# A change to a kernel

A Trainium2 kernel in Tile for eight cores. Each change is traced through the code before it is run; then its result is given, and at the end why.

## The inputs

From the reference program:

~~~python
kernel_name = 'mk_conv_preact_d2_conv_nchw512_769f76'
~~~

The reference program's inputs, by name, type and shape, before any split over the cores:

~~~text
x: bfloat16 [2, 512, 64, 64]
L0_conv_dw_w: bfloat16 [512, 1, 3, 3]
L0_conv_dw_b: bfloat16 [512]
L0_conv_ln_g: bfloat16 [512]
L0_conv_ln_b: bfloat16 [512]
L0_conv_off_w: bfloat16 [512, 288]
L0_conv_off_b: bfloat16 [288]
L0_conv_mask_w: bfloat16 [512, 144]
L0_conv_mask_b: bfloat16 [144]
L0_conv_in_w: bfloat16 [512, 512]
L0_conv_in_b: bfloat16 [512]
L0_conv_out_w: bfloat16 [512, 512]
L0_conv_out_b: bfloat16 [512]
L1_conv_Wq: bfloat16 [64, 512]
L1_conv_Wk: bfloat16 [64, 512]
L1_conv_Wv: bfloat16 [512, 512]
L1_conv_align_w: bfloat16 [64]
L1_conv_Wfc: bfloat16 [512, 512]
L1_conv_bfc: bfloat16 [512]
L1_conv_gamma: bfloat16 [512]
L1_conv_beta: bfloat16 [512]
~~~

## The kernel

This version passes the check below. Parts that the changes do not touch are left out, as marked.

~~~python
import numpy as np
import concourse.bass as bass
from concourse import mybir
from concourse.kernels.custom_comms.operand import DstId, remote_transfer
from concourse.libnrt import PhysicalAddress, get_dma_mask_from_physical, logical_to_physical_core_id
BF = mybir.dt.bfloat16
F32 = mybir.dt.float32
I32 = mybir.dt.int32
AF = mybir.ActivationFunctionType
OP = mybir.AluOpType
AX = mybir.AxisListType
ALL = [list(range(8))]
NODE = 128
def input_shard_spec():
    return {"x": ("core_a", None, None, None)}
def _tables():
    t = np.zeros((8, 128, 16), np.float32)
    pos = np.zeros((8, 8, 128, 18), np.float32)
    p = np.arange(128)
    h, w = p // 64, p % 64
    for c in range(8):
        s = c % 4
# ... lines 23 to 38 left out
    return t, pos, cst
def _peer(arm, r):
    lg = arm.logical - arm.logical % 8 + r
    return logical_to_physical_core_id(lg, arm.node_id_4, trn_type="TRN2")
def _transfer(arm, r, mask, sem, src, dst):
    pa = PhysicalAddress.from_phys(_peer(arm, r))
    return remote_transfer(dst_ids=[DstId(rid=pa.rid, pnc=pa.pnc)], dma_engine_mask=mask,
                           remote_sem=sem.sem, src=src, dst=dst)
def _share(arm, peers, n):
    taken, masks = 0, []
    for r in peers:
        free = get_dma_mask_from_physical(arm.pa.phys, _peer(arm, r)) & ~taken
        mine = [e for e in range(16) if free >> e & 1][:n]
        assert len(mine) == n
        m = sum(1 << e for e in mine)
        taken |= m
        masks.append(m)
    return masks
def kernel(tc, ins, outs):
    nc = tc.nc
    V, S, G, T, Y = nc.vector, nc.scalar, nc.gpsimd, nc.tensor, nc.sync
# ... lines 60 to 67 left out
    offd = nc.dram_tensor("offd", [8, 128, 288], F32)
    mkd = nc.dram_tensor("mkd", [8, 128, 144], BF)
    xpfd = nc.dram_tensor("xpfd", [4096, 512], BF)
    ufd = nc.dram_tensor("ufd", [8, 128, 512], BF)
    def act(out, in_, f, **kw):
        return S.activation(out, in_, f, **kw)
    def tt(e, o, a, b, op):
        return e.tensor_tensor(o, a, b, op)
    def ts(e, o, a, s1, s2, op0, op1=None):
        if op1 is None:
            return e.tensor_scalar(o, a, s1, None, op0)
        return e.tensor_scalar(o, a, s1, s2, op0, op1)
    with tc.sbuf_pool(name="per", bufs=1) as per:
        cf = per.tile([128, 320], F32, name="cf")
        tb = per.tile([128, 16], F32, name="tb")
        x1 = per.tile([128, 4, 1024], BF, name="x1")
        ident = per.tile([128, 128], BF, name="ident")
        onesf = per.tile([128, 128], F32, name="onesf")
        onesb = per.tile([128, 128], BF, name="onesb")
        flg = per.tile([1, 2], F32, name="flg")
        pv = per.tile([128, 28], F32, name="pv")
        sc1 = per.tile([128, 4, 2], F32, name="sc1")
        sc2 = per.tile([128, 4, 2], F32, name="sc2")
        WqkT = per.tile([128, 4, 128], BF, name="WqkT")
        WfcT = per.tile([128, 4, 512], BF, name="WfcT")
        Wcm = per.tile([128, 4, 512], BF, name="Wcm")
        nhalf = per.tile([128, 4], F32, name="nhalf")
        aw = per.tile([64, 1], F32, name="aw")
        awb = per.tile([64, 1], BF, name="awb")
        def pvc(i, a):
            return pv[:, i * 4 + a:i * 4 + a + 1]
        def gn_exchange(st, w_ap, nm, pool, pspool, div16=True):
            al = pool.tile([128, 8, 8], F32, name="al" + nm)
            with tc.collective(replica_groups=ALL, shared_outs=[al[:]], sems=1) as cc:
                (rv,) = cc.sems
                cc.remote_dma_broadcast_einops(
                    al[:], st[:].rearrange("p a t -> p (a t)"), remote_sem=rv, repeat="R p f -> S p R f")
                cc.wait_inc(rv, 16, acquire=[al[:]])
            tmp = pool.tile([128, 8, 8], F32, name="tmp" + nm)
            av = al[:].rearrange("p r f -> p f r")
            tt(V, tmp[:], av, w_ap.unsqueeze(1).to_broadcast([128, 8, 8]), OP.mult)
            gs = pool.tile([128, 8], F32, name="gs" + nm)
            V.tensor_reduce(gs[:], tmp[:], AX.X, OP.add)
            res = pool.tile([128, 4, 2], F32, name="res" + nm)
            if div16:
                pg = pspool.tile([128, 512], F32, name="pg" + nm, tag="ps")
                T.matmul(pg[:, 0:8], cf[:, 128:256], gs[:], start=True, stop=True)
                V.tensor_copy(res[:].rearrange("p a t -> p (a t)"), pg[:, 0:8])
            else:
                V.tensor_copy(res[:].rearrange("p a t -> p (a t)"), gs[:])
            return res
        def rstd_of(o, res, eps, pool, nm):
            m2 = pool.tile([128, 4], F32, name="m2" + nm)
            tt(V, m2[:], res[:, :, 0], res[:, :, 0], OP.mult)
            tt(V, m2[:], res[:, :, 1], m2[:], OP.subtract)
            ts(V, m2[:], m2[:], 0.0, eps, OP.max, OP.add)
            tt(G, o, m2[:], nhalf[:], OP.pow)
        def chan_stats(st, agg):
            V.tensor_copy(st[:, :, 0], agg[:, :, 0])
            tt(V, st[:, :, 1], agg[:, :, 0], agg[:, :, 0], OP.mult)
            tt(V, st[:, :, 1], st[:, :, 1], agg[:, :, 1], OP.add)
        with tc.sbuf_pool(name="l0", bufs=1) as l0, tc.psum_pool(name="psA", bufs=4) as psA:
            def bank(nm, dt=F32, tag="ps"):
                return psA.tile([128, 512 if dt == F32 else 1024], dt, name=nm, tag=tag, bufs=4 if tag == "ps" else 2)
            X = [l0.tile([128, 12, 512], BF, name="X%d" % i) for i in range(5)]
            A = [l0.tile([128, 5, 80], BF, name="A%d" % j) for j in range(8)]
            PR = [l0.tile([128, 2560], BF, name="PR%d" % i) for i in range(4)]
            UT = l0.tile([128, 4, 1024], BF, name="UT")
            utf = UT[:].rearrange("p k t -> p (k t)")
            out_w = l0.tile([128, 4, 512], BF, name="out_w")
            xs = l0.tile([128, 4, 20, 64], BF, name="xs")
# ... lines 139 to 141 left out
            dww = l0.tile([128, 4, 9], BF, name="dww")
# ... lines 143 to 150 left out
            Y.dma_start(xs[:, :, 18:20], xv[:, :, bass.ds(bot_i, 2), :])
            in_raw = utf[:, 0:2048].rearrange("p (a n) -> p a n", a=4)
            owr = utf[:, 2048:3200].rearrange("p (a n) -> p a n", a=4)
            mwr = utf[:, 3200:3776].rearrange("p (a n) -> p a n", a=4)
            Y.dma_start(in_raw, ins["L0_conv_in_w"].rearrange("(a p) n -> p a n", p=128))
            pvr = l0.tile([28, 128], BF, name="pvr")
            names = ["L0_conv_dw_b", "L0_conv_ln_g", "L0_conv_ln_b", "L0_conv_out_b",
                     "L1_conv_bfc", "L1_conv_gamma", "L1_conv_beta"]
            in_bb = l0.tile([1, 512], BF, name="in_bb")
            S.dma_start(in_bb[:], ins["L0_conv_in_b"][:].unsqueeze(0))
            for i, n in enumerate(names):
                Y.dma_start(pvr[4 * i:4 * i + 4, :], ins[n].rearrange("(a p) -> a p", p=128))
            Y.dma_start(owr, ins["L0_conv_off_w"].rearrange("(a p) n -> p a n", p=128))
            Y.dma_start(mwr, ins["L0_conv_mask_w"].rearrange("(a p) n -> p a n", p=128))
            obr = l0.tile([1, 432], BF, name="obr")
            S.dma_start(obr[:, 0:288], ins["L0_conv_off_b"][:].unsqueeze(0))
            S.dma_start(obr[:, 288:432], ins["L0_conv_mask_b"][:].unsqueeze(0))
            S.dma_start(awb[:], ins["L1_conv_align_w"][:].unsqueeze(1), allow_slow_non_contiguous=True)
            ow = ins["L0_conv_out_w"].rearrange("(g k q) n -> q g k n", g=16, k=4, q=8)
            for q in range(8):
                Y.dma_start(out_w[q * 16:(q + 1) * 16, :, :], ow[q])
            bs = l0.tile([128, 4, 2, 6], F32, name="bs")
            agg = l0.tile([128, 4, 2], F32, name="agg")
            st = l0.tile([128, 4, 2], F32, name="st")
            G.memset(nhalf[:], -0.5)
            G.memset(onesf[:], 1.0)
            G.memset(onesb[:], 1.0)
            ones512 = l0.tile([128, 128], BF, name="ones512")
            G.memset(ones512[:], 1.0 / 512.0)
            for a in range(4):
                for i in range(2):
                    V.bn_stats(bs[:, a, i, :], xs[:, a, 2 + 8 * i:10 + 8 * i, :].rearrange("p h w -> p (h w)"))
                V.bn_aggr(agg[:, a, :], bs[:, a].rearrange("p i s -> p (i s)"))
            chan_stats(st, agg)
            res = gn_exchange(st, tb[:, 4:12], "g1", l0, psA)
            V.tensor_copy(ident[:], cf[:, 0:128])
            diag = [PR[a][:, 0:1152].rearrange("p (k n) -> p k n", k=9) for a in range(4)]
            dwf = l0.tile([128, 4, 9], F32, name="dwf")
            V.tensor_copy(dwf[:], dww[:])
            for a in range(4):
                for k in range(9):
                    ts(V, diag[a][:, k, :], ident[:], dwf[:, a, k:k + 1], None, OP.mult)
            in_w = l0.tile([128, 4, 512], BF, name="in_w")
            in_bp = l0.tile([1, 512], BF, name="in_bp")
            V.tensor_copy(in_bp[:].rearrange("p (c g) -> p c g", g=16), in_bb[:].rearrange("p (g c) -> p c g", g=16))
            for a in range(4):
                act(in_w[:, a, :].rearrange("p (c g) -> p c g", g=16),
                    in_raw[:, a, :].rearrange("p (g c) -> p c g", g=16), AF.Copy)
            pvt = bank("pvt", BF)
            T.transpose(pvt[:, 0:28], pvr[:], ident[0:28, 0:28])
            act(pv[:], pvt[:, 0:28], AF.Copy)
            rstd_of(sc1[:, :, 0], res, 1e-5, l0, "g1")
            tt(V, sc1[:, :, 1], res[:, :, 0], sc1[:, :, 0], OP.mult)
            ts(V, sc1[:, :, 1], sc1[:, :, 1], -1.0, None, OP.mult)
            scm = l0.tile([128, 2, 4, 2], F32, name="scm")
            for i in range(2):
                ts(V, scm[:, i], sc1[:], tb[:, 2 + i:3 + i], None, OP.mult)
            xnt = l0.tile([128, 4, 12, 2, 64], BF, name="xnt")
            for a in range(4):
                s_, b_ = sc1[:, a, 0:1], sc1[:, a, 1:2]
                ts(V, xnt[:, a, 2:12, 0, :], xs[:, a, 2:12, :], s_, b_, OP.mult, OP.add)
                ts(V, xnt[:, a, 0:10, 1, :], xs[:, a, 8:18, :], s_, b_, OP.mult, OP.add)
                ts(V, xnt[:, a, 0:2, 0, :], xs[:, a, 0:2, :], scm[:, 0, a, 0:1], scm[:, 0, a, 1:2], OP.mult, OP.add)
                ts(V, xnt[:, a, 10:12, 1, :], xs[:, a, 18:20, :], scm[:, 1, a, 0:1], scm[:, 1, a, 1:2], OP.mult, OP.add)
            wom = l0.tile([128, 4, 432], BF, name="wom")
            obp = l0.tile([1, 432], BF, name="obp")
# ... lines 217 to 225 left out
            neg1 = l0.tile([128, 1], F32, name="neg1")
            G.memset(neg1[:], -1.0)
            zrow = l0.tile([1, 400], BF, name="zrow")
            G.memset(zrow[:], 0.0)
            fl = l0.tile([128, 2], F32, name="fl")
            def conv(h_, tag, xc, rng):
                for a in rng:
                    pc = bank("pc", tag=tag)
                    pcv = pc[:].rearrange("p (j h w) -> p j h w", j=4, h=2)
                    taps = [(1, 1)] + [(ky, kx) for ky in range(3) for kx in range(3) if (ky, kx) != (1, 1)]
                    for n, (ky, kx) in enumerate(taps):
                        j0 = 4 * h_ + 1 + ky
                        o0, i0, w = max(0, 1 - kx), max(0, kx - 1), 64 - abs(kx - 1)
                        T.matmul(pcv[:, :, :, o0:o0 + w], diag[a][:, ky * 3 + kx, :],
                                 xnt[:, a, j0:j0 + 4, :, i0:i0 + w], start=(n == 0), stop=(n == 8))
                    act(xc[:, a, :], pc[:], AF.Identity, bias=pvc(0, a))
            def xproj(rng):
                for j in rng:
                    px_ = bank("pxp", tag="px")
                    for a in range(4):
                        T.matmul(px_[:], xnt[:, a, j].rearrange("p h w -> p (h w)"), in_w[:, a, :], start=(a == 0), stop=False)
                    T.matmul(px_[:], onesb[0:1, :], in_bp[:], start=False, stop=True)
                    m_ = tb[:, 0:1] if j < 2 else tb[:, 1:2] if j >= 10 else onesf[:, 0:1]
                    if j % 3:
                        ts(V, X[2][:, j, :], px_[:], m_, None, OP.mult)
                    else:
                        act(X[2][:, j, :], px_[:], AF.Copy, scale=m_)
                    if j % 4 == 3:
                        js = slice(j - 3, j + 1)
                        for i, d in ((0, -2), (1, -1), (3, 1), (4, 2)):
                            for h in range(2):
                                lo, n = h * 64, 64 - abs(d)
                                do, so = (lo - d, lo) if d < 0 else (lo, lo + d)
                                Y.dma_start(X[i][do:do + n, js, :], X[2][so:so + n, js, :])
            def weights(h_, xc):
                dum = l0.tile([1, 1], F32, name="dum", tag="dum")
                pm = bank("pm")
                for a in range(4):
                    T.matmul(pm[:], ones512[:], xc[:, a, :], start=(a == 0), stop=(a == 3))
                mn = l0.tile([128, 512], BF, name="mn", tag="mn")
                act(mn[:], pm[:], AF.Copy)
                tt(V, xc[:], xc[:], mn[:].unsqueeze(1).to_broadcast([128, 4, 512]), OP.subtract)
                sq = l0.tile([128, 4, 512], BF, name="sq", tag="xg", bufs=2)
                act(sq[:], xc[:], AF.Square)
                act(dum[:], onesf[0:1, 0:1], AF.Gelu)
                yield
                pq = bank("pq")
                for j in range(4):
                    for a in range(4):
                        T.matmul(pq[:, j:j + 1], sq[:, a, j * 128:(j + 1) * 128], ones512[:, 0:1],
                                 start=(j == 0 and a == 0), stop=(j == 3 and a == 3))
                vr = l0.tile([128, 4], F32, name="vr", tag="vr")
                ts(V, vr[:], pq[:, 0:4], 1e-5, None, OP.add)
                tt(G, vr[:], vr[:], nhalf[:], OP.pow)
                dg = l0.tile([128, 4, 128], BF, name="dg", tag="dg")
                for j in range(4):
                    ts(V, dg[:, j, :], ident[:], vr[:, j:j + 1], None, OP.mult)
                yield
                prs = bank("prs")
                T.matmul(prs[:], onesb[:], dg[:].rearrange("p j t -> p (j t)"), start=True, stop=True)
                rs = l0.tile([128, 512], BF, name="rs", tag="mn")
                act(rs[:], prs[:], AF.Copy)
                tt(V, xc[:], xc[:], rs[:].unsqueeze(1).to_broadcast([128, 4, 512]), OP.mult)
                xg = l0.tile([128, 4, 512], BF, name="xg", tag="xg", bufs=2)
                for a in range(4):
                    act(xg[:, a, :], xc[:, a, :], AF.Gelu, scale=pvc(1, a), bias=pvc(2, a))
                act(dum[:], onesf[0:1, 0:1], AF.Exp)
                yield
                of = l0.tile([128, 4, 432], F32, name="of", tag="of")
                for j in range(4):
                    po = bank("po")
                    for a in range(4):
                        T.matmul(po[:, 0:432], xg[:, a, j * 128:(j + 1) * 128], wom[:, a, :], start=(a == 0), stop=False)
                    T.matmul(po[:, 0:432], onesb[0:1, :], obp[:], start=False, stop=True)
                    act(of[:, j, :], po[:, 0:432], AF.Copy)
                lf = of[:, :, 288:432]
                l = lf.rearrange("p j (k g) -> p j k g", g=16)
                mx = l0.tile([128, 4, 16], F32, name="mx", tag="mx")
                tmx = l0.tile([128, 4, 4, 16], F32, name="tmx", tag="tmx")
                tf = tmx[:].rearrange("p j k g -> p j (k g)")
                def fold(op):
                    tt(V, tf, lf[:, :, 0:64], lf[:, :, 64:128], op)
                    tt(V, tf[:, :, 0:32], tf[:, :, 0:32], tf[:, :, 32:64], op)
                    tt(V, mx[:], tf[:, :, 0:16], tf[:, :, 16:32], op)
                    tt(V, mx[:], mx[:], lf[:, :, 128:144], op)
# ... lines 311 to 315 left out
                hm = l0.tile([128, 3, 4, 288], BF, name="hm", tag="hm")
                act(hm[:, 0], o, AF.Relu, scale=-1.0)
                act(hm[:, 2], o, AF.Relu)
                ab = l0.tile([128, 4, 288], BF, name="ab", tag="ab")
                act(ab[:], o, AF.Abs)
                act(hm[:, 1], ab[:], AF.Identity, scale=-1.0, bias=onesf[:, 0:1])
                fold(OP.add)
                V.reciprocal(mx[:], mx[:])
                mk = l0.tile([128, 4, 144], BF, name="mk", tag="mk")
# ... lines 325 to 327 left out
                my = l0.tile([128, 3, 4, 144], BF, name="my", tag="my")
                tt(V, my[:], mk[:].unsqueeze(1).to_broadcast([128, 3, 4, 144]), hm[:, :, :, 144:288], OP.mult)
                Bts = []
                for dy in range(3):
                    Bt = l0.tile([128, 3, 4, 144], BF, name="Bt%d" % dy, tag="Bt", bufs=3)
                    tt(V, Bt[:], my[:, dy].unsqueeze(1).to_broadcast([128, 3, 4, 144]), hm[:, :, :, 0:144], OP.mult)
                    Bts.append(Bt)
                jk = l0.tile([128, 4, 288], BF, name="jk", tag="jk")
                act(jk[:].rearrange("p j f -> p (j f)"), ab[:].rearrange("p j f -> p (j f)"), AF.Relu,
                    bias=neg1[:, 0:1], accum_out=fl[:, h_:h_ + 1])
                yield
                for j in range(4):
                    pa = bank("pa")
                    T.matmul(pa[:, 0:400], onesb[0:1, :], zrow[:], start=True, stop=False)
                    pav = pa[:, 0:400].rearrange("p (x f) -> p x f", x=5)
                    for dy in range(3):
                        for dx in range(3):
                            T.matmul(pav[:, dx:dx + 3, dy * 16:dy * 16 + 48], ident[:],
                                     Bts[dy][:, dx, j, :].rearrange("p (k f) -> p k f", k=3),
                                     start=False, stop=(dy == 2 and dx == 2))
                    act(A[4 * h_ + j][:].rearrange("p x f -> p (x f)"), pa[:, 0:400], AF.Copy)
            bs2 = l0.tile([128, 4, 8, 6], F32, name="bs2")
            def residual(jj):
                cs = slice(jj * 128, (jj + 1) * 128)
                for a2 in range(2):
                    pl = bank("pl", tag="px")
                    for u in range(2):
                        a = 2 * a2 + u
                        po_ = pl[:, u * 128:(u + 1) * 128]
                        T.matmul(po_, ident[:], xs[:, a, 2:18, :].rearrange("p (h j) w -> p j h w", h=2)[:, jj],
                                 start=(u == 0), stop=False)
                        for k in range(4):
                            T.matmul(po_, out_w[:, k, a * 128:(a + 1) * 128], UT[:, k, cs],
                                     start=False, stop=(u == 1 and k == 3))
                    for u in range(2):
                        a = 2 * a2 + u
                        act(x1[:, a, cs], pl[:, u * 128:(u + 1) * 128], AF.Identity, bias=pvc(3, a))
                        V.bn_stats(bs2[:, a, jj, :], x1[:, a, cs])
            pus = {}
            def sample(jj, rng=range(5)):
                if jj not in pus:
                    pus[jj] = bank("puT", tag="pp")
                pu = pus[jj]
                n = 20 * rng[0]
                for dx in rng:
                    pr = PR[(5 * jj + dx) % 4]
                    tt(V, pr[:].rearrange("p (y c g) -> p y c g", y=5, g=16),
                       X[dx][:, jj:jj + 5, :].rearrange("p y (c g) -> p y c g", g=16),
                       A[jj][:, dx, :].rearrange("p (y g) -> p y g", g=16).unsqueeze(2).to_broadcast([128, 5, 32, 16]),
                       OP.mult)
                    for dy in range(5):
                        for k in range(4):
                            n += 1
                            T.matmul(pu[:, k * 128:(k + 1) * 128], pr[:, dy * 512 + k * 128:dy * 512 + (k + 1) * 128], ident[:],
                                     start=(n == 1), stop=(n == 100))
                if rng[-1] == 4:
                    act(UT[:, :, jj * 128:(jj + 1) * 128], pu[:].rearrange("p (k t) -> p k t", k=4), AF.Copy)
                    residual(jj)
            xcs = [l0.tile([128, 4, 512], BF, name="xc%d" % h) for h in range(2)]
# ... lines 387 to 406 left out
            flm = l0.tile([128, 1], F32, name="flm")
            V.tensor_copy(aw[0:64], awb[:])
            aab = l0.tile([64, 1], F32, name="aab")
# ... lines 410 to 444 left out
            with tc.If(fv != 0):
                with tc.sbuf_pool(name="fb", bufs=1) as fb:
                    Xf = [t[:].rearrange("p j c -> p (j c)") for t in X]
                    W = Xf[0][:, 0:4096].bitcast(F32).rearrange("p (a b) -> p a b", b=64)
# ... lines 449 to 469 left out
                    og = fb.tile([128, 18], F32, name="og")
                    mo = fb.tile([128, 9], BF, name="mo")
                    mf = fb.tile([128, 9], F32, name="mf")
                    ps_ = fb.tile([128, 18], F32, name="ps_")
                    hx = fb.tile([128, 2, 64], F32, name="hx")
                    uo = fb.tile([128, 32], BF, name="uo")
# ... lines 476 to 521 left out
            st2 = l0.tile([128, 4, 2], F32, name="st2")
            ag2 = l0.tile([128, 4, 2], F32, name="ag2")
# ... lines 524 to 530 left out
        with tc.sbuf_pool(name="l1", bufs=1) as l1:
            b16 = l1.tile([128, 4], BF, name="b16")
            V.tensor_copy(b16[:], sc2[:, :, 1])
            WqkS = l1.tile([128, 4, 128], BF, name="WqkS")
            WfcS = l1.tile([128, 4, 512], BF, name="WfcS")
            WcmS = l1.tile([128, 4, 512], BF, name="WcmS")
# ... lines 537 to 540 left out
            for a in range(4):
                ts(V, WfcS[:, a, :], WfcT[:, a, :], sc2[:, a, 0:1], None, OP.mult)
            QK = l1.tile([128, 1024], BF, name="QK")
            QQ = l1.tile([128, 1024], BF, name="QQ")
            Klo = l1.tile([64, 512], BF, name="Klo")
            kr = l1.tile([128, 3, 512], BF, name="kr")
            Vo = [l1.tile([128, 4, 512], BF, name="Vo%d" % i) for i in range(2)]
            Vr = [l1.tile([128, 3, 4, 512], BF, name="Vr%d" % i) for i in range(2)]
            cvx = l1.tile([128, 4, 1024], F32, name="cvx")
            qkb = l1.tile([128, 1], F32, name="qkb")
            tbias = l1.tile([128, 4], F32, name="tbias")
            cv = l1.tile([128, 4, 1024], BF, name="cv")
            bs3 = l1.tile([128, 4, 2, 6], F32, name="bs3")
            dn = [l1.tile([128, 512], F32, name="dn%d" % i) for i in range(2)]
            mxb = l1.tile([128, 1024], F32, name="mxb")
            def vslot(t):
                return (t % 4) // 2, t % 2 + 2 * (t // 4)
            def kpair(s, t):
                c = slice(t * 128, (t + 1) * 128)
                if s == 0:
                    return Klo[:, c], QK[64:128, 512 + t * 128:512 + (t + 1) * 128]
                return kr[0:64, s - 1, c], kr[64:128, s - 1, c]
            def vtile(s, t, a):
                c = slice(a * 128, (a + 1) * 128)
                h, i = vslot(t)
                return Vo[h][:, i, c] if s == 0 else Vr[h][:, s - 1, i, c]
            order = [(0, t) for t in range(4)] + [(s, 2 * h + t) for h in range(2) for s in range(1, 4) for t in range(2)]
            TAIL = 4
            with tc.psum_pool(name="psU", bufs=1) as psU, tc.psum_pool(name="psS", bufs=2) as psS:
                nb = [0]
                def bq(nm):
                    nb[0] += 1
                    return psU.tile([128, 512], F32, name=nm, tag="acc%d" % (nb[0] % 4))
                def attention(guard):
                    steps = [(qc, i) for qc in range(2) for i in range(16)]
                    ps = {}
                    def scores(qc, i):
                        qs = slice(qc * 512, (qc + 1) * 512)
                        sp = psS.tile([128, 2, 512], F32, name="sp", tag="sp")
                        for u, k in enumerate(kpair(*order[i])):
                            T.matmul(sp[:, u, :], k, QQ[64 * u:64 * u + 64, qs], start=True, stop=True)
                        if guard:
                            for u in range(2):
                                tt(V, sp[:, u, :], sp[:, u, :], mxb[:, qs], OP.add)
                        P = l1.tile([128, 2, 512], BF, name="P", tag="P", bufs=TAIL + 2)
                        act(P[:].rearrange("p u t -> p (u t)"), sp[:].rearrange("p u t -> p (u t)"), AF.Exp)
                        for u in range(2):
                            if i + u == 0:
                                V.tensor_copy(dn[qc][:], P[:, u, :])
                            else:
                                tt(V, dn[qc][:], dn[qc][:], P[:, u, :], OP.add)
                        ps[qc, i] = P
                    def values(acc, qc, i, a):
                        s, t = order[i]
                        for u in range(2):
                            T.matmul(acc[a][:], vtile(s, t + 4 * u, a), ps[qc, i][:, u, :],
                                     start=(i + u == 0), stop=(i == 15 and u == 1))
                    def inverse(qc):
                        spd = psS.tile([128, 2, 512], F32, name="spd", tag="sp")
                        for j in range(4):
                            T.matmul(spd[:, 1, j:j + 1], dn[qc][:, j * 128:(j + 1) * 128], onesf[:, 0:1],
                                     start=(j == 0), stop=(j == 3))
                        rq = l1.tile([128, 4], F32, name="rq", tag="rq")
                        V.reciprocal(rq[:], spd[:, 1, 0:4])
                        dg = l1.tile([128, 512], F32, name="dg", tag="dg")
                        for j in range(4):
                            ts(V, dg[:, j * 128:(j + 1) * 128], cf[:, 0:128], rq[:, j:j + 1], None, OP.mult)
                        T.matmul(spd[:, 0, :], onesf[:], dg[:], start=True, stop=True)
                        rc = l1.tile([128, 512], F32, name="rc", tag="rc")
                        act(rc[:], spd[:, 0, :], AF.Copy)
                        return rc
                    def finish(num, rc, qc, a):
                        qs = slice(qc * 512, (qc + 1) * 512)
                        tp = l1.tile([128, 512], F32, name="tp", tag="tp", bufs=2)
                        tt(V, tp[:], num, rc[:], OP.mult)
                        tt(V, cv[:, a, qs], tp[:], cvx[:, a, qs], OP.add)
                        V.bn_stats(bs3[:, a, qc, :], cv[:, a, qs])
                    scores(*steps[0])
                    for n, (qc, i) in enumerate(steps):
                        if qc == 1 and i == 16 - TAIL:
                            break
                        if n + 1 < len(steps):
                            scores(*steps[n + 1])
                        if i == 0:
                            acc = [psU.tile([128, 512], F32, name="acc%d" % a) for a in range(4)]
                        for a in range(4):
                            values(acc, qc, i, a)
                        if i == 15:
                            raw = l1.tile([128, 4, 512], F32, name="raw")
# ... lines 630 to 669 left out
                with tc.collective(replica_groups=ALL, shared_outs=[kr[:], Vr[0][:], Vr[1][:]], sems=3, stream="kv") as cc:
                    for arm in tc.SwitchCoreId([mybir.EngineType.Pool], n=4 * NODE):
# ... lines 672 to 680 left out
                        for h in range(2):
                            cc.remote_dma_fused([
                                _transfer(arm, r, m, cc.sems[1 + h], Vo[h][:].rearrange("p j c -> p (j c)"),
                                          Vr[h][:, s].rearrange("p j c -> p (j c)"))
                                for r, m, s in zip(peers, masks, slot)])
                    cc.wait_inc(cc.sems[0], 30, acquire=[kr[:]])
                    cc.wait_inc(cc.sems[1], 15, acquire=[Vr[0][:]])
                    cc.wait_inc(cc.sems[2], 15, acquire=[Vr[1][:]])
                pt2 = bq("pt2")
                for o_ in range(4):
# ... lines 691 to 703 left out
                with tc.If(fa != 0):
                    with tc.sbuf_pool(name="fm", bufs=1) as fm:
                        for q in range(8):
                            mt = fm.tile([128, 8], F32, name="mt")
                            for c in range(8):
                                pz = bq("pz")
                                s_, u = c // 2, c % 2
                                if s_ == 0:
                                    kk = Klo[:] if u == 0 else QK[64:128, 512:1024]
                                else:
                                    kk = kr[64 * u:64 * u + 64, s_ - 1, :]
                                T.matmul(pz[:], QQ[64 * u:64 * u + 64, q * 128:(q + 1) * 128], kk, start=True, stop=True)
                                V.tensor_reduce(mt[:, c:c + 1], pz[:], AX.X, OP.max)
                            m1 = fm.tile([128, 1], F32, name="m1")
                            V.tensor_reduce(m1[:], mt[:], AX.X, OP.max)
                            mb = fm.tile([128, 128], F32, name="mb")
                            ts(V, mb[:], cf[:, 0:128], m1[:, 0:1], -1.0, OP.mult, OP.mult)
                            pz2 = bq("pz2")
                            T.matmul(pz2[:, 0:128], onesf[:], mb[:], start=True, stop=True)
                            V.tensor_copy(mxb[:, q * 128:(q + 1) * 128], pz2[:, 0:128])
                    attention(True)
            st3 = l1.tile([128, 4, 2], F32, name="st3")
            ag3 = l1.tile([128, 4, 2], F32, name="ag3")
            for a in range(4):
                V.bn_aggr(ag3[:, a, :], bs3[:, a].rearrange("p i s -> p (i s)"))
            chan_stats(st3, ag3)
            w8 = l1.tile([128, 8], F32, name="w8")
            V.memset(w8[:], 0.125)
            res3 = gn_exchange(st3, w8[:], "b", l1, None, div16=False)
            sc3 = l1.tile([128, 4, 2], F32, name="sc3")
            rstd_of(sc3[:, :, 0], res3, 1e-5, l1, "b")
            tt(V, sc3[:, :, 0], sc3[:, :, 0], pv[:, 20:24], OP.mult)
            tt(V, sc3[:, :, 1], res3[:, :, 0], sc3[:, :, 0], OP.mult)
            tt(V, sc3[:, :, 1], pv[:, 24:28], sc3[:, :, 1], OP.subtract)
            fin = [l1.tile([128, 1024], BF, name="fin%d" % a) for a in range(4)]
            ev = [l1.tile([128, 7, 1024], BF, name="ev%d" % a) for a in range(4)]
            ov = out.rearrange("b (a p) h w -> b a p (h w)", p=128)
            for a in range(4):
                t_ = l1.tile([128, 1024], BF, name="t_", tag="t_", bufs=2)
                act(t_[:], cv[:, a, :], AF.Relu, scale=sc3[:, a, 0:1], bias=sc3[:, a, 1:2])
                tt(V, fin[a][:].rearrange("p (h j w) -> p j h w", h=2, j=8),
                   t_[:].rearrange("p (j h w) -> p j h w", j=8, h=2),
                   x1[:, a, :].rearrange("p (j h w) -> p j h w", j=8, h=2), OP.add)
            with tc.collective(replica_groups=ALL, shared_outs=[t[:] for t in ev], sems=8, stream="fin") as cc:
                for arm in tc.SwitchCoreId([mybir.EngineType.Pool, mybir.EngineType.SP], n=4 * NODE):
                    me = arm.logical % 8
                    if me:
                        mask = get_dma_mask_from_physical(arm.pa.phys, _peer(arm, 0))
                        for a in range(4):
                            cc.remote_dma_fused([_transfer(arm, 0, mask, cc.sems[4 * (me // 4) + a], fin[a][:],
                                                           ev[a][:, me - 1, :])])
                    else:
                        cc.wait_entry_barrier(synchronizes=[t[:] for t in ev])
                        for b in range(2):
                            n = sum(bin(get_dma_mask_from_physical(_peer(arm, r), arm.pa.phys)).count("1")
                                    for r in range(4 * b, 4 * b + 4) if r)
                            for a in range(4):
                                cc.wait_inc(cc.sems[4 * b + a], n, acquire=[ev[a][:, 0:3, :] if b == 0 else ev[a][:, 3:7, :]])
                        for a in range(4):
                            Y.dma_start(ov[0, a, :, 0:1024], fin[a][:])
                            Y.dma_start(ov[0, a, :, 1024:4096], ev[a][:, 0:3, :].rearrange("p r t -> p (r t)"))
                        for a in range(4):
                            Y.dma_start(ov[1, a], ev[a][:, 3:7, :].rearrange("p r t -> p (r t)"))
~~~

## The check

Each version is built for the chip and then run in the instruction-level simulator with its race detector on. The run must end, and the outputs must be finite and agree with the reference within bounds. A version can fail by a data race, a semaphore race, a deadlock, NaN or inf, wrong values, a read of memory that it has not written, or a refusal by the build. The simulator fills memory that was never written with NaN and refuses most reads of bytes that still belong to an earlier tile. Tile gives a tile its slot at its first write; tiles of one tag take their slots in the order in which the code first writes them, while other ready work may be reordered; a deadlock over slots is found when the kernel is built. The race detector takes semaphore waits and drains, with what follows from them, as order. Queue order serves between TensorE's matmuls and transposes, except in the row-tile case below; on another engine it does not order a compute instruction's write after an earlier compute instruction's read, whatever the distance. It also counts as data races, when nothing orders them, two engines on one PSUM bank and 32-partition quadrant, reads included; two matmuls from different row tiles of one tiling mode into one bank and quadrant; and two Pool instructions in which different Q7 cores both read or both write the same 16 partitions, the cores being counted from each operand's start partition. A wait on an engine's compute instruction covers its earlier compute instructions. Most reads of SBUF or PSUM bytes last written under another tensor's name are refused, padding included.

## Change 1, to the kernel above

~~~diff
--- before.py
+++ after.py
@@ -160,15 +160,10 @@
             S.dma_start(in_bb[:], ins["L0_conv_in_b"][:].unsqueeze(0))
             for i, n in enumerate(names):
                 Y.dma_start(pvr[4 * i:4 * i + 4, :], ins[n].rearrange("(a p) -> a p", p=128))
-            Y.dma_start(owr, ins["L0_conv_off_w"].rearrange("(a p) n -> p a n", p=128))
-            Y.dma_start(mwr, ins["L0_conv_mask_w"].rearrange("(a p) n -> p a n", p=128))
             obr = l0.tile([1, 432], BF, name="obr")
             S.dma_start(obr[:, 0:288], ins["L0_conv_off_b"][:].unsqueeze(0))
             S.dma_start(obr[:, 288:432], ins["L0_conv_mask_b"][:].unsqueeze(0))
             S.dma_start(awb[:], ins["L1_conv_align_w"][:].unsqueeze(1), allow_slow_non_contiguous=True)
-            ow = ins["L0_conv_out_w"].rearrange("(g k q) n -> q g k n", g=16, k=4, q=8)
-            for q in range(8):
-                Y.dma_start(out_w[q * 16:(q + 1) * 16, :, :], ow[q])
             bs = l0.tile([128, 4, 2, 6], F32, name="bs")
             agg = l0.tile([128, 4, 2], F32, name="agg")
             st = l0.tile([128, 4, 2], F32, name="st")
@@ -183,7 +178,17 @@
                 V.bn_aggr(agg[:, a, :], bs[:, a].rearrange("p i s -> p (i s)"))
             chan_stats(st, agg)
             res = gn_exchange(st, tb[:, 4:12], "g1", l0, psA)
+            for t_ in (utf[:, 2048:2049], utf[:, 3200:3201], out_w[:, 0, 0:1]):
+                V.tensor_copy(t_, res[:, 0, 0:1])
+            Y.dma_start(owr, ins["L0_conv_off_w"].rearrange("(a p) n -> p a n", p=128))
+            Y.dma_start(mwr, ins["L0_conv_mask_w"].rearrange("(a p) n -> p a n", p=128))
+            ow = ins["L0_conv_out_w"].rearrange("(g k q) n -> q g k n", g=16, k=4, q=8)
+            for q in range(8):
+                Y.dma_start(out_w[q * 16:(q + 1) * 16, :, :], ow[q])
             V.tensor_copy(ident[:], cf[:, 0:128])
+            warm = bank("warm", tag="px")
+            for i in range(28):
+                T.matmul(warm[:], onesb[:], X[0][:, 0, :], start=(i == 0), stop=(i == 27))
             diag = [PR[a][:, 0:1152].rearrange("p (k n) -> p k n", k=9) for a in range(4)]
             dwf = l0.tile([128, 4, 9], F32, name="dwf")
             V.tensor_copy(dwf[:], dww[:])
@@ -196,6 +201,12 @@
             for a in range(4):
                 act(in_w[:, a, :].rearrange("p (c g) -> p c g", g=16),
                     in_raw[:, a, :].rearrange("p (g c) -> p c g", g=16), AF.Copy)
+            in_bm = l0.tile([128, 3, 512], BF, name="in_bm")
+            pib = bank("pib")
+            T.matmul(pib[:], onesb[0:1, :], in_bp[:], start=True, stop=True)
+            act(in_bm[:, 0, :], pib[:], AF.Copy)
+            for v in range(2):
+                act(in_bm[:, 1 + v, :], pib[:], AF.Copy, scale=tb[:, v:v + 1])
             pvt = bank("pvt", BF)
             T.transpose(pvt[:, 0:28], pvr[:], ident[0:28, 0:28])
             act(pv[:], pvt[:, 0:28], AF.Copy)
@@ -243,13 +254,12 @@
                 for j in rng:
                     px_ = bank("pxp", tag="px")
                     for a in range(4):
-                        T.matmul(px_[:], xnt[:, a, j].rearrange("p h w -> p (h w)"), in_w[:, a, :], start=(a == 0), stop=False)
-                    T.matmul(px_[:], onesb[0:1, :], in_bp[:], start=False, stop=True)
-                    m_ = tb[:, 0:1] if j < 2 else tb[:, 1:2] if j >= 10 else onesf[:, 0:1]
-                    if j % 3:
-                        ts(V, X[2][:, j, :], px_[:], m_, None, OP.mult)
+                        T.matmul(px_[:], xnt[:, a, j].rearrange("p h w -> p (h w)"), in_w[:, a, :], start=(a == 0), stop=(a == 3))
+                    if 2 <= j < 10:
+                        tt(V, X[2][:, j, :], px_[:], in_bm[:, 0, :], OP.add)
                     else:
-                        act(X[2][:, j, :], px_[:], AF.Copy, scale=m_)
+                        v = 0 if j < 2 else 1
+                        V.scalar_tensor_tensor(X[2][:, j, :], px_[:], tb[:, v:v + 1], in_bm[:, 1 + v, :], OP.mult, OP.add)
                     if j % 4 == 3:
                         js = slice(j - 3, j + 1)
                         for i, d in ((0, -2), (1, -1), (3, 1), (4, 2)):
@@ -267,7 +277,7 @@
                 tt(V, xc[:], xc[:], mn[:].unsqueeze(1).to_broadcast([128, 4, 512]), OP.subtract)
                 sq = l0.tile([128, 4, 512], BF, name="sq", tag="xg", bufs=2)
                 act(sq[:], xc[:], AF.Square)
-                act(dum[:], onesf[0:1, 0:1], AF.Gelu)
+                act(dum[:], sq[0:1, 3, 511:512], AF.Gelu)
                 yield
                 pq = bank("pq")
                 for j in range(4):
@@ -289,7 +299,7 @@
                 xg = l0.tile([128, 4, 512], BF, name="xg", tag="xg", bufs=2)
                 for a in range(4):
                     act(xg[:, a, :], xc[:, a, :], AF.Gelu, scale=pvc(1, a), bias=pvc(2, a))
-                act(dum[:], onesf[0:1, 0:1], AF.Exp)
+                act(dum[:], xg[0:1, 3, 511:512], AF.Exp)
                 yield
                 of = l0.tile([128, 4, 432], F32, name="of", tag="of")
                 for j in range(4):
@@ -332,8 +342,7 @@
                     Bt = l0.tile([128, 3, 4, 144], BF, name="Bt%d" % dy, tag="Bt", bufs=3)
                     tt(V, Bt[:], my[:, dy].unsqueeze(1).to_broadcast([128, 3, 4, 144]), hm[:, :, :, 0:144], OP.mult)
                     Bts.append(Bt)
-                jk = l0.tile([128, 4, 288], BF, name="jk", tag="jk")
-                act(jk[:].rearrange("p j f -> p (j f)"), ab[:].rearrange("p j f -> p (j f)"), AF.Relu,
+                act(ab[:].rearrange("p j f -> p (j f)"), ab[:].rearrange("p j f -> p (j f)"), AF.Relu,
                     bias=neg1[:, 0:1], accum_out=fl[:, h_:h_ + 1])
                 yield
                 for j in range(4):
@@ -368,18 +377,19 @@
                 if jj not in pus:
                     pus[jj] = bank("puT", tag="pp")
                 pu = pus[jj]
-                n = 20 * rng[0]
+                n = 16 * rng[0]
                 for dx in rng:
                     pr = PR[(5 * jj + dx) % 4]
                     tt(V, pr[:].rearrange("p (y c g) -> p y c g", y=5, g=16),
                        X[dx][:, jj:jj + 5, :].rearrange("p y (c g) -> p y c g", g=16),
                        A[jj][:, dx, :].rearrange("p (y g) -> p y g", g=16).unsqueeze(2).to_broadcast([128, 5, 32, 16]),
                        OP.mult)
-                    for dy in range(5):
+                    tt(G, pr[:, 0:512], pr[:, 0:512], pr[:, 512:1024], OP.add)
+                    for dy in (2, 3, 4, 0):
                         for k in range(4):
                             n += 1
                             T.matmul(pu[:, k * 128:(k + 1) * 128], pr[:, dy * 512 + k * 128:dy * 512 + (k + 1) * 128], ident[:],
-                                     start=(n == 1), stop=(n == 100))
+                                     start=(n == 1), stop=(n == 80))
                 if rng[-1] == 4:
                     act(UT[:, :, jj * 128:(jj + 1) * 128], pu[:].rearrange("p (k t) -> p k t", k=4), AF.Copy)
                     residual(jj)
@@ -550,8 +560,8 @@
             qkb = l1.tile([128, 1], F32, name="qkb")
             tbias = l1.tile([128, 4], F32, name="tbias")
             cv = l1.tile([128, 4, 1024], BF, name="cv")
-            bs3 = l1.tile([128, 4, 2, 6], F32, name="bs3")
-            dn = [l1.tile([128, 512], F32, name="dn%d" % i) for i in range(2)]
+            dn = [[l1.tile([128, 512], F32, name="dn%d%d" % (i, u)) for u in range(2)] for i in range(2)]
+            sums = l1.tile([128, 2, 2, 4], F32, name="sums")
             mxb = l1.tile([128, 1024], F32, name="mxb")
             def vslot(t):
                 return (t % 4) // 2, t % 2 + 2 * (t // 4)
@@ -565,7 +575,7 @@
                 h, i = vslot(t)
                 return Vo[h][:, i, c] if s == 0 else Vr[h][:, s - 1, i, c]
             order = [(0, t) for t in range(4)] + [(s, 2 * h + t) for h in range(2) for s in range(1, 4) for t in range(2)]
-            TAIL = 4
+            TAIL = 6
             with tc.psum_pool(name="psU", bufs=1) as psU, tc.psum_pool(name="psS", bufs=2) as psS:
                 nb = [0]
                 def bq(nm):
@@ -585,10 +595,11 @@
                         P = l1.tile([128, 2, 512], BF, name="P", tag="P", bufs=TAIL + 2)
                         act(P[:].rearrange("p u t -> p (u t)"), sp[:].rearrange("p u t -> p (u t)"), AF.Exp)
                         for u in range(2):
-                            if i + u == 0:
-                                V.tensor_copy(dn[qc][:], P[:, u, :])
+                            e = V if u == 0 else G
+                            if i == 0:
+                                e.tensor_copy(dn[qc][u][:], P[:, u, :])
                             else:
-                                tt(V, dn[qc][:], dn[qc][:], P[:, u, :], OP.add)
+                                tt(e, dn[qc][u][:], dn[qc][u][:], P[:, u, :], OP.add)
                         ps[qc, i] = P
                     def values(acc, qc, i, a):
                         s, t = order[i]
@@ -598,8 +609,9 @@
                     def inverse(qc):
                         spd = psS.tile([128, 2, 512], F32, name="spd", tag="sp")
                         for j in range(4):
-                            T.matmul(spd[:, 1, j:j + 1], dn[qc][:, j * 128:(j + 1) * 128], onesf[:, 0:1],
-                                     start=(j == 0), stop=(j == 3))
+                            for u in range(2):
+                                T.matmul(spd[:, 1, j:j + 1], dn[qc][u][:, j * 128:(j + 1) * 128], onesf[:, 0:1],
+                                         start=(j == 0 and u == 0), stop=(j == 3 and u == 1))
                         rq = l1.tile([128, 4], F32, name="rq", tag="rq")
                         V.reciprocal(rq[:], spd[:, 1, 0:4])
                         dg = l1.tile([128, 512], F32, name="dg", tag="dg")
@@ -614,7 +626,9 @@
                         tp = l1.tile([128, 512], F32, name="tp", tag="tp", bufs=2)
                         tt(V, tp[:], num, rc[:], OP.mult)
                         tt(V, cv[:, a, qs], tp[:], cvx[:, a, qs], OP.add)
-                        V.bn_stats(bs3[:, a, qc, :], cv[:, a, qs])
+                        jk = l1.tile([128, 512], BF, name="jk", tag="jk", bufs=2)
+                        act(jk[:], cv[:, a, qs], AF.Identity, accum_out=sums[:, qc, 0, a:a + 1])
+                        act(jk[:], cv[:, a, qs], AF.Square, accum_out=sums[:, qc, 1, a:a + 1])
                     scores(*steps[0])
                     for n, (qc, i) in enumerate(steps):
                         if qc == 1 and i == 16 - TAIL:
@@ -722,14 +736,16 @@
                             T.matmul(pz2[:, 0:128], onesf[:], mb[:], start=True, stop=True)
                             V.tensor_copy(mxb[:, q * 128:(q + 1) * 128], pz2[:, 0:128])
                     attention(True)
-            st3 = l1.tile([128, 4, 2], F32, name="st3")
-            ag3 = l1.tile([128, 4, 2], F32, name="ag3")
-            for a in range(4):
-                V.bn_aggr(ag3[:, a, :], bs3[:, a].rearrange("p i s -> p (i s)"))
-            chan_stats(st3, ag3)
-            w8 = l1.tile([128, 8], F32, name="w8")
-            V.memset(w8[:], 0.125)
-            res3 = gn_exchange(st3, w8[:], "b", l1, None, div16=False)
+            st3 = l1.tile([128, 2, 4], F32, name="st3")
+            tt(V, st3[:], sums[:, 0], sums[:, 1], OP.add)
+            al3 = l1.tile([128, 8, 8], F32, name="al3")
+            with tc.collective(replica_groups=ALL, shared_outs=[al3[:]], sems=1) as cc:
+                cc.remote_dma_broadcast_einops(
+                    al3[:], st3[:].rearrange("p t a -> p (t a)"), remote_sem=cc.sems[0], repeat="R p f -> S p R f")
+                cc.wait_inc(cc.sems[0], 16, acquire=[al3[:]])
+            res3 = l1.tile([128, 4, 2], F32, name="res3")
+            V.tensor_reduce(res3[:].rearrange("p a t -> p t a"), al3[:].rearrange("p r (t a) -> p t a r", t=2), AX.X, OP.add)
+            ts(V, res3[:], res3[:], 1.0 / 8192.0, None, OP.mult)
             sc3 = l1.tile([128, 4, 2], F32, name="sc3")
             rstd_of(sc3[:, :, 0], res3, 1e-5, l1, "b")
             tt(V, sc3[:, :, 0], sc3[:, :, 0], pv[:, 20:24], OP.mult)
@@ -745,7 +761,7 @@
                    t_[:].rearrange("p (j h w) -> p j h w", j=8, h=2),
                    x1[:, a, :].rearrange("p (j h w) -> p j h w", j=8, h=2), OP.add)
             with tc.collective(replica_groups=ALL, shared_outs=[t[:] for t in ev], sems=8, stream="fin") as cc:
-                for arm in tc.SwitchCoreId([mybir.EngineType.Pool, mybir.EngineType.SP], n=4 * NODE):
+                for arm in tc.SwitchCoreId([mybir.EngineType.Pool, mybir.EngineType.SP, mybir.EngineType.Activation], n=4 * NODE):
                     me = arm.logical % 8
                     if me:
                         mask = get_dma_mask_from_physical(arm.pa.phys, _peer(arm, 0))
@@ -761,6 +777,6 @@
                                 cc.wait_inc(cc.sems[4 * b + a], n, acquire=[ev[a][:, 0:3, :] if b == 0 else ev[a][:, 3:7, :]])
                         for a in range(4):
                             Y.dma_start(ov[0, a, :, 0:1024], fin[a][:])
+                        for a in range(4):
                             Y.dma_start(ov[0, a, :, 1024:4096], ev[a][:, 0:3, :].rearrange("p r t -> p (r t)"))
-                        for a in range(4):
-                            Y.dma_start(ov[1, a], ev[a][:, 3:7, :].rearrange("p r t -> p (r t)"))
+                            S.dma_start(ov[1, a], ev[a][:, 3:7, :].rearrange("p r t -> p (r t)"))
~~~

### Trace

1. The hunks in diff order.
- Startup loads: the `owr`, `mwr` and eight `out_w` DMAs move from before the first exchange to after it. Three one-column Vector writes precede them.
- `warm`: 28 matmuls into one `px` bank, reading `onesb` and `X[0][:, 0, :]`.
- `in_bm` [128, 3, 512] BF, filled from a new `ps` bank `pib`.
- `xproj`: the bias matmul goes; evacuation becomes `tt` or `scalar_tensor_tensor`.
- `weights`: the two `dum` activations read `sq` and `xg`; `jk` goes and the Relu writes `ab` in place.
- `sample`: GpSimd adds two slices of `pr`; 80 matmuls replace 100.
- Attention: `dn` splits into four tiles, `sums` replaces `bs3`, `TAIL` is 6, `P` has 8 buffers, and a new `jk` has two.
- Third statistics: raw sums are exchanged through `al3`.
- Final collective: Activation joins the switch and issues the `ov[1]` stores.

2. Moved loads. The new writes hit `utf` columns 2048 and 3200 and `out_w[:, 0, 0]`. `owr` is 2048:3200 (4·288) and `mwr` is 3200:3776 (4·144), so each marker sits inside bytes the following DMA rewrites. Could a late marker overwrite a weight? Each DMA overlaps its marker in the same tile, so the tracked write-after-write orders the DMA later. `in_raw` ends at 2048 and is untouched. `wom` is built after these loads in program order, and `out_w` is first read in `residual`. Closed.

3. Warm matmuls. `bank("warm", tag="px")` has shape [128, 512] F32, one bank; the tags are `ps` 4, `px` 2, `pp` 2, eight banks in all. i=0 starts, i=13 accumulates, i=27 stops. Nobody reads the bank, and the next `px` tile opens with `start=True`. Who writes `X[0][:, 0, :]` first? The shifted copies into `X[0]` come later and reach partitions 2:64 and 66:128 only. The sampled multiply reads all 128 partitions, so the border partitions must be filled elsewhere, and that line is not printed. Whether the fill precedes this read is undecided here; it is the open point of the hunk. `onesb` was set by GpSimd earlier.

4. Bias. `pib` gets ones-row times `in_bp`: K=1, N=512. `in_bm[:, 0]` is the bias, and 1 and 2 are the bias times `tb` columns 0 and 1. For j=0 the old result is m·(x+b) and the new one is x·m + b·m. At j=5, mask 1 gives x+b. At j=11, v=1 gives the column 1 mask. Does a Vector instruction take two PSUM tensors? No: `px_` is the only PSUM input and `in_bm` is in SBUF. The group now ends at a=3 with `stop`. Correct.

5. `dum` and `ab`. `sq[0:1, 3, 511:512]` is written by the preceding Square, and `xg` there by the a=3 Gelu. The result is never used. The in-place Relu reads and writes `ab` element for element; the printed reader `hm[:, 1]` comes earlier on the same engine and is a tracked dependency. `Bts` depend on `hm`, not `ab`. The accumulator still sums relu(|o|−1). Lines 325–327 are hidden but stand before the Relu, so any `ab` access there is also tracked in that order.

6. `sample`. For jj=0, dx=0: the Vector product fills 2560 columns, GpSimd writes slice 0 += slice 1, then dy = 2, 3, 4, 0. Slice 1 is consumed once through the add, so no term is lost. n runs 1..16; dx=2 gives 33..48; dx=4 gives 65..80, stop at 80. A partial range starting at 2 begins at n=32, consistent. Only n=1 starts, clearing the bank's bits; the k=1..3 columns find clear bits and overwrite. Can dy=0 read before GpSimd finishes? It overlaps the GpSimd output and is ordered. The add works in SBUF only, and one extra bf16 rounding of pair sums is small.

7. Denominators. At i=0, V copies P[:, 0] and G copies P[:, 1]; at i=7 and i=15 each adds to its own tile. No bytes are shared. `inverse` issues eight matmuls into `spd[:, 1]`: j=0,u=0 starts the bank, j=0,u=1 accumulates in column 0, j=1,u=0 finds a clear bit and overwrites, j=3,u=1 stops. The sum is the old one. The guarded rerun copies again at i=0.

8. `TAIL` 6. The loop breaks at qc=1, i=10, after `scores` for i=10 was issued at i=9. `order[10:16]` is exactly the six remote tiles of h=1. If the hidden tail keeps P for i=10..15, six are live against eight slots. Lines 630–669 are left out, so the tail itself is not traced.

9. Space, in bytes per partition, small tiles padded to 32. `per`: 20096. `l1` large: weights 9216, QK and QQ 4096, Klo 1024, kr 3072, Vo 8192, Vr 24576, cvx 16384, cv 8192, dn 8192, mxb 4096, P 16384, dg 2048, rc 2048, tp 4096, jk 2048, raw 8192, fin 8192, ev 57344, t_ 4096: 191488. Small: b16, qkb, tbias, rq, st3, res3, sc3, m2 at 32 each, sums 64, al3 256: 576. The sum is 212160. `fm` adds 576, giving 212736 against about 212,800. The margin is under 100 bytes before hidden tiles, so the printed part fits, and a refusal cannot be shown. `l0` printed tiles sum to roughly 190 KB, plus 20 KB of `per`, near 210 KB: `in_bm` adds 3072 and `jk` frees 2304, a net growth of 768.

10. Statistics. `finish` writes `sums[:, qc, 0, a]` and `[qc, 1, a]`: 2·2·4 columns, all written before the add. Both Activation writes go to `jk`, tracked. The sum over qc gives [t, a]; `al3` is viewed as p t a r and reduced over r=8 into `res3` as t, a. The divisor 8192 = 8 cores·1024. This gives mean and E[x²], what `rstd_of` expects. All F32.

11. Final stores. `S.dma_start` sits in an arm whose list now names Activation. The `wait_inc` calls for b=1 acquire `ev[a][:, 3:7]`, the bytes the `ov[1]` stores read, before the stores in program order. The Trainium skill's DMA page says completion, not queue placement, orders dependent DMAs; here the two stores have disjoint destinations and only read `ev`. Each a stores 1024 + 3072 = 4096 columns and 4096 columns.

12. Weighing. No traced hunk breaks arithmetic, groups or ordering. What remains are two points not decided on the page: the unprinted fill of `X[0]` (a read of unwritten memory if late) and the margin of under 100 bytes (a build refusal if hidden tiles exceed it). The riskiest new access is the warm read of `X[0][:, 0, :]`; its support is the need for a fill of all borders, not a printed line. The riskiest arithmetic change, the GpSimd pair add, is closed by `for dy in (2, 3, 4, 0)`. The forecast is a pass, with the build refusal as the first alternative.

Verdict before the run: it passes the check (chance of passing: 68 in 100).

### Result

The version was refused by the build.

~~~text
ValueError: Not enough space for pool "fb" with 0.84375 kb per partition, max_allocated=0 in MemoryType.SB. There was 0.25 kb per partition left
Pool allocated at kernel.py:456
~~~

## Trying a fix

Pool `fb` asks 0.84375 kb, or 864 bytes, where 0.25 kb is left. Its printed tiles make exactly that, padded to 32 bytes: `og` 96, `mo` 32, `mf` 64, `ps_` 96, `hx` 512, `uo` 64. `fb` opens while `per` and `l0` are live. The new line `in_bm = l0.tile([128, 3, 512], BF, name="in_bm")` adds 3072 bytes to `l0`; dropping `jk` returns 2304. The net growth of 768 turned 1024 free bytes into 256. Step 9 counts that growth but never adds `fb`. A repair must free at least 608 bytes. Two of the three rows of `in_bm` only hold the bias times a mask. Adding the plain bias and then masking the sum, for the four border rows, needs one row and frees 2048 bytes. The bias matmuls stay removed.

~~~diff
--- before.py
+++ after.py
@@ -202,10 +202,8 @@
                 act(in_w[:, a, :].rearrange("p (c g) -> p c g", g=16),
                     in_raw[:, a, :].rearrange("p (g c) -> p c g", g=16), AF.Copy)
-            in_bm = l0.tile([128, 3, 512], BF, name="in_bm")
+            in_bm = l0.tile([128, 512], BF, name="in_bm")
             pib = bank("pib")
             T.matmul(pib[:], onesb[0:1, :], in_bp[:], start=True, stop=True)
-            act(in_bm[:, 0, :], pib[:], AF.Copy)
-            for v in range(2):
-                act(in_bm[:, 1 + v, :], pib[:], AF.Copy, scale=tb[:, v:v + 1])
+            act(in_bm[:], pib[:], AF.Copy)
             pvt = bank("pvt", BF)
             T.transpose(pvt[:, 0:28], pvr[:], ident[0:28, 0:28])
@@ -256,9 +254,8 @@
                     for a in range(4):
                         T.matmul(px_[:], xnt[:, a, j].rearrange("p h w -> p (h w)"), in_w[:, a, :], start=(a == 0), stop=(a == 3))
-                    if 2 <= j < 10:
-                        tt(V, X[2][:, j, :], px_[:], in_bm[:, 0, :], OP.add)
-                    else:
+                    tt(V, X[2][:, j, :], px_[:], in_bm[:], OP.add)
+                    if j < 2 or j >= 10:
                         v = 0 if j < 2 else 1
-                        V.scalar_tensor_tensor(X[2][:, j, :], px_[:], tb[:, v:v + 1], in_bm[:, 1 + v, :], OP.mult, OP.add)
+                        ts(V, X[2][:, j, :], X[2][:, j, :], tb[:, v:v + 1], None, OP.mult)
                     if j % 4 == 3:
                         js = slice(j - 3, j + 1)
~~~

With one bias row, 2304 bytes are free for the 864 of `fb`. The border rows become m·(x+b), the kernel's old value, with the sum rounded to bf16 before the mask; the in-place multiply is tracked and precedes the shifted copies in program order. What the first fault may have hidden stays: step 9 leaves under 100 bytes in `l1` before left-out tiles, and the `warm` read of `X[0]` rests on an unprinted fill. Those weigh more than the patch itself. Chance of passing: 66 in 100.

The patched version passed the check.

The build accepts the patched version and the check passes; it was not run on a chip. The patch cures the shortage: one bias row returns 2048 bytes, and the bias matmuls stay removed. It gives up the single `scalar_tensor_tensor` on the border rows for an add and a multiply, with one bf16 rounding before the mask. The `warm` matmuls and the `l1` growth passed with the rest, but no run tested either hunk alone.

## Why change 1 failed

The rule is that pools alive at the same time share the 208 KiB of a partition: `fb` is allocated on top of `per` and `l0`, even though its branch is conditional. The indentation of the code shows `fb` opened inside both, and the message's remainder agrees with their sum; the Trainium skill's SBUF page supplies the usable size. Before the change only 160 bytes of slack, beyond what `fb` takes, protected these lines.

On a chip. The build refuses this version, so no program exists and nothing reaches a chip.

The trace in hindsight. Step 9 went wrong. It summed `l1` in bytes with its nested `fm`, but closed `l0`, which had also grown and encloses `fb`, with "near 210 KB" and "a net growth of 768", and never added the `fb` pool.

The printed tiles give `per` 20096 and `l0` 191872, together 211968. With `fb` that is 212832, almost no margin under about 208 KiB. The message's remainder implies about 600 bytes of `l0` tiles beyond the printed ones. The second norm, visible through `st2`, `ag2` and `sc2`, likely accounts for 576 of them through its own `al`, `tmp`, `gs` and `res` from `gn_exchange`. The printed sum already contains the growth, so such a small margin with `l0` tiles still hidden was the warning.

Step 12 did rank a build refusal as the first alternative, but tied it to the small margin of `l1`, which is another pool. The patched version keeps `l1` as the change made it and builds. The other doubt, the `warm` read of `X[0][:, 0, :]`, also stands unchanged in the patched version, which passes.

To carry over. When a change adds a tile to a nearly full SBUF pool, add up that pool in padded bytes together with every pool opened inside it, conditional fallback pools included, and count the helper tiles of each call.
